# Keep-warm matmuls on the tensor engine in the start-up and the first two pipeline trips

A Trainium2 kernel in raw Bass, reviewed for correctness before it was run.

## The reference

~~~python
import numpy as np
import jax
import jax.numpy as jnp
def _softmax(x, axis=-1):
    return jax.nn.softmax(x, axis=axis)
def _gelu(x):
    return jax.nn.gelu(x, approximate=True)
def _silu(x):
    return jax.nn.silu(x)
def _sigmoid(x):
    return jax.nn.sigmoid(x)
def _layernorm(x, axis=-1, eps=1e-05):
    m = jnp.mean(x, axis=axis, keepdims=True)
    v = jnp.var(x, axis=axis, keepdims=True)
    return (x - m) / jnp.sqrt(v + eps)
def _scatter_add(tgt, idx, src, axis=0):
    return tgt.at[idx].add(src)
def _segment_sum(src, seg, n):
    return jax.ops.segment_sum(src, seg, n)
kernel_name = 'mk_seq_preln_d1_jaxref_r8_710799'
def setup_inputs(seed: int=0):
    np.random.seed(seed)
    _w = jnp.asarray
    def _L0_attn_setup():
        import jax, jax.numpy as jnp
        import numpy as np
        CHUNK = 32
        def _l2norm(x):
            return x * jax.lax.rsqrt(jnp.sum(x * x, -1, keepdims=True) + 1e-06)
        def _short_conv(x, w):
            K = w.shape[-1]
            L = x.shape[1]
            xp = jnp.pad(x, ((0, 0), (K - 1, 0), (0, 0)))
            y = sum((xp[:, t:t + L, :] * w[:, t] for t in range(K)))
            return jax.nn.silu(y)
        def _fir_conv(x, w):
            B, L, H, D = x.shape
            K = w.shape[-1]
            xf = x.reshape(B, L, H * D).transpose(0, 2, 1)
            wf = w.reshape(H * D, 1, K)
            y = jax.lax.conv_general_dilated(xf, wf, (1,), [(K - 1, 0)], feature_group_count=H * D, dimension_numbers=('NCH', 'OIH', 'NCH'))
            return y.transpose(0, 2, 1).reshape(B, L, H, D)
        def _delta_rule(q, k, v, beta, chunk=CHUNK):
            B, H, L, Dk = q.shape
            Dv = v.shape[-1]
            pad = -L % chunk
            if pad:
                q, k, v = (jnp.pad(t, ((0, 0), (0, 0), (0, pad), (0, 0))) for t in (q, k, v))
                beta = jnp.pad(beta, ((0, 0), (0, 0), (0, pad)))
            Lp = L + pad
            n = Lp // chunk
            q = _l2norm(q)
            k = _l2norm(k)
            v = v * beta[..., None]
            kb = k * beta[..., None]
            resh = lambda t: t.reshape(B, H, n, chunk, -1)
            q, k, v, kb = map(resh, (q, k, v, kb))
            tri = jnp.triu(jnp.ones((chunk, chunk), bool))
            tri_s = jnp.triu(tri, 1)
            A = jnp.where(tri, 0.0, -jnp.einsum('bhncd,bhnmd->bhncm', kb, k))
            for i in range(1, chunk):
                A = A.at[..., i, :i].add(jnp.einsum('...j,...jk->...k', A[..., i, :], A[..., :, :i]))
            T = A + jnp.eye(chunk, dtype=A.dtype)
            u = T @ v
            w = T @ kb
            def step(S, inp):
                qi, ki, ui, wi = inp
                attn = jnp.where(tri_s, 0.0, qi @ jnp.swapaxes(ki, -1, -2))
                u_i = ui - wi @ S
                o = qi @ S + attn @ u_i
                S = S + jnp.swapaxes(ki, -1, -2) @ u_i
                return (S, o)
            S0 = jnp.zeros((B, H, Dk, Dv), q.dtype)
            blocks = lambda t: jnp.moveaxis(t, 2, 0)
            S, out = jax.lax.scan(step, S0, (blocks(q), blocks(k), blocks(u), blocks(w)))
            out = jnp.moveaxis(out, 0, 2).reshape(B, H, Lp, Dv)[:, :, :L]
            return (out, S)
        key = jax.random.key(seed)
        B, L, D, H = (2, 256, 128, 4)
        Dv = D // H
        ks = jax.random.split(key, 16)
        nrm = lambda k, s, sc: jax.random.normal(k, s, jnp.float32) * sc
        gate_in_dim = D + 2 * H * 4
        hid = 2 * D
        return {'hidden_states': nrm(ks[0], (B, L, D), 1.0), 'Wq': nrm(ks[1], (D, D), D ** (-0.5)), 'Wk': nrm(ks[2], (D, D), D ** (-0.5)), 'Wv': nrm(ks[3], (D, D), D ** (-0.5)), 'Wb': nrm(ks[4], (H, D), D ** (-0.5)), 'qconv_w': nrm(ks[5], (D, 4), 0.5), 'kconv_w': nrm(ks[6], (D, 4), 0.5), 'vconv_w': nrm(ks[7], (D, 4), 0.5), 'fir_short_w': jnp.zeros((H, Dv, 3)).at[..., -1].set(1.0) + nrm(ks[8], (H, Dv, 3), 0.02), 'fir_long_w': jnp.zeros((H, Dv, 63)).at[..., -1].set(1.0) + nrm(ks[9], (H, Dv, 63), 0.02), 'gate_w1': nrm(ks[10], (hid, gate_in_dim), gate_in_dim ** (-0.5)), 'gate_b1': jnp.zeros((hid,), jnp.float32), 'gate_w2': nrm(ks[11], (H * 4, hid), hid ** (-0.5)), 'log_temp': jnp.zeros((H,), jnp.float32), 'base_bias': jnp.zeros((H, 4)).at[:, 3].set(2.0), 'floor_raw': jnp.full((H, 4), float(np.log(0.5)), jnp.float32), 'onorm_w': jnp.ones((Dv,), jnp.float32), 'Wo': nrm(ks[12], (D, D), D ** (-0.5))}
    _L0_attn_in = _L0_attn_setup()
    def _L0_ffn_setup():
        import jax, jax.numpy as jnp
        import numpy as np
        B, S, H, I, E, K = (2, 256, 128, 256, 8, 2)
        key = jax.random.key(seed)
        k1, k2, k3, k4, k5 = jax.random.split(key, 5)
        scale_h = 1.0 / np.sqrt(H)
        scale_i = 1.0 / np.sqrt(I)
        return {'x': jax.random.normal(k1, (B, S, H), dtype=jnp.float32), 'Wg': jax.random.normal(k2, (H, E), dtype=jnp.float32) * scale_h, 'W11': jax.random.normal(k3, (E, H, I), dtype=jnp.float32) * scale_h, 'W12': jax.random.normal(k4, (E, H, I), dtype=jnp.float32) * scale_h, 'W2': jax.random.normal(k5, (E, I, H), dtype=jnp.float32) * scale_i}
    _L0_ffn_in = _L0_ffn_setup()
    _d = {'L0_attn_hidden_states': _L0_attn_in['hidden_states'], 'L0_attn_Wq': _L0_attn_in['Wq'], 'L0_attn_Wk': _L0_attn_in['Wk'], 'L0_attn_Wv': _L0_attn_in['Wv'], 'L0_attn_Wb': _L0_attn_in['Wb'], 'L0_attn_qconv_w': _L0_attn_in['qconv_w'], 'L0_attn_kconv_w': _L0_attn_in['kconv_w'], 'L0_attn_vconv_w': _L0_attn_in['vconv_w'], 'L0_attn_fir_short_w': _L0_attn_in['fir_short_w'], 'L0_attn_fir_long_w': _L0_attn_in['fir_long_w'], 'L0_attn_gate_w1': _L0_attn_in['gate_w1'], 'L0_attn_gate_b1': _L0_attn_in['gate_b1'], 'L0_attn_gate_w2': _L0_attn_in['gate_w2'], 'L0_attn_log_temp': _L0_attn_in['log_temp'], 'L0_attn_base_bias': _L0_attn_in['base_bias'], 'L0_attn_floor_raw': _L0_attn_in['floor_raw'], 'L0_attn_onorm_w': _L0_attn_in['onorm_w'], 'L0_attn_Wo': _L0_attn_in['Wo'], 'L0_ffn_Wg': _L0_ffn_in['Wg'], 'L0_ffn_W11': _L0_ffn_in['W11'], 'L0_ffn_W12': _L0_ffn_in['W12'], 'L0_ffn_W2': _L0_ffn_in['W2']}
    _x0 = _d['L0_attn_hidden_states']
    _d['L0_attn_hidden_states'] = jax.random.normal(jax.random.fold_in(jax.random.key(seed), 1), (8, 256, 128), dtype=_x0.dtype)
    del _x0
    return _d
def reference(L0_attn_hidden_states, L0_attn_Wq, L0_attn_Wk, L0_attn_Wv, L0_attn_Wb, L0_attn_qconv_w, L0_attn_kconv_w, L0_attn_vconv_w, L0_attn_fir_short_w, L0_attn_fir_long_w, L0_attn_gate_w1, L0_attn_gate_b1, L0_attn_gate_w2, L0_attn_log_temp, L0_attn_base_bias, L0_attn_floor_raw, L0_attn_onorm_w, L0_attn_Wo, L0_ffn_Wg, L0_ffn_W11, L0_ffn_W12, L0_ffn_W2):
    def _L0_attn_ref(hidden_states, Wq, Wk, Wv, Wb, qconv_w, kconv_w, vconv_w, fir_short_w, fir_long_w, gate_w1, gate_b1, gate_w2, log_temp, base_bias, floor_raw, onorm_w, Wo):
        import jax, jax.numpy as jnp
        import numpy as np
        CHUNK = 32
        def _l2norm(x):
            return x * jax.lax.rsqrt(jnp.sum(x * x, -1, keepdims=True) + 1e-06)
        def _short_conv(x, w):
            K = w.shape[-1]
            L = x.shape[1]
            xp = jnp.pad(x, ((0, 0), (K - 1, 0), (0, 0)))
            y = sum((xp[:, t:t + L, :] * w[:, t] for t in range(K)))
            return jax.nn.silu(y)
        def _fir_conv(x, w):
            B, L, H, D = x.shape
            K = w.shape[-1]
            xf = x.reshape(B, L, H * D).transpose(0, 2, 1)
            wf = w.reshape(H * D, 1, K)
            y = jax.lax.conv_general_dilated(xf, wf, (1,), [(K - 1, 0)], feature_group_count=H * D, dimension_numbers=('NCH', 'OIH', 'NCH'))
            return y.transpose(0, 2, 1).reshape(B, L, H, D)
        def _delta_rule(q, k, v, beta, chunk=CHUNK):
            B, H, L, Dk = q.shape
            Dv = v.shape[-1]
            pad = -L % chunk
            if pad:
                q, k, v = (jnp.pad(t, ((0, 0), (0, 0), (0, pad), (0, 0))) for t in (q, k, v))
                beta = jnp.pad(beta, ((0, 0), (0, 0), (0, pad)))
            Lp = L + pad
            n = Lp // chunk
            q = _l2norm(q)
            k = _l2norm(k)
            v = v * beta[..., None]
            kb = k * beta[..., None]
            resh = lambda t: t.reshape(B, H, n, chunk, -1)
            q, k, v, kb = map(resh, (q, k, v, kb))
            tri = jnp.triu(jnp.ones((chunk, chunk), bool))
            tri_s = jnp.triu(tri, 1)
            A = jnp.where(tri, 0.0, -jnp.einsum('bhncd,bhnmd->bhncm', kb, k))
            for i in range(1, chunk):
                A = A.at[..., i, :i].add(jnp.einsum('...j,...jk->...k', A[..., i, :], A[..., :, :i]))
            T = A + jnp.eye(chunk, dtype=A.dtype)
            u = T @ v
            w = T @ kb
            def step(S, inp):
                qi, ki, ui, wi = inp
                attn = jnp.where(tri_s, 0.0, qi @ jnp.swapaxes(ki, -1, -2))
                u_i = ui - wi @ S
                o = qi @ S + attn @ u_i
                S = S + jnp.swapaxes(ki, -1, -2) @ u_i
                return (S, o)
            S0 = jnp.zeros((B, H, Dk, Dv), q.dtype)
            blocks = lambda t: jnp.moveaxis(t, 2, 0)
            S, out = jax.lax.scan(step, S0, (blocks(q), blocks(k), blocks(u), blocks(w)))
            out = jnp.moveaxis(out, 0, 2).reshape(B, H, Lp, Dv)[:, :, :L]
            return (out, S)
        B, L, D = hidden_states.shape
        H = log_temp.shape[0]
        P = 4
        q = _short_conv(hidden_states @ Wq.T, qconv_w).reshape(B, L, H, -1)
        k = _short_conv(hidden_states @ Wk.T, kconv_w).reshape(B, L, H, -1)
        v = _short_conv(hidden_states @ Wv.T, vconv_w).reshape(B, L, H, -1)
        beta = jax.nn.sigmoid(hidden_states @ Wb.T)
        tr = lambda t: jnp.swapaxes(t, 1, 2)
        delta, _S = _delta_rule(tr(q), tr(k), tr(v), jnp.swapaxes(beta, 1, 2))
        delta = jnp.swapaxes(delta, 1, 2)
        short = _fir_conv(v, fir_short_w)
        longp = _fir_conv(v, fir_long_w)
        paths = (short, longp, delta, v)
        def stats(p):
            m = p.mean(-1)
            va = p.var(-1)
            return jnp.stack([m, va], -1).reshape(B, L, H * 2)
        gate_in = jnp.concatenate([hidden_states] + [stats(p) for p in paths], -1)
        hmid = jax.nn.gelu(gate_in @ gate_w1.T + gate_b1, approximate=False)
        logits = hmid @ gate_w2.T + base_bias.reshape(-1)
        temp = jax.nn.softplus(log_temp) + 0.0001
        logits = logits.reshape(B, L, H, P) / temp[None, None, :, None]
        probs = jax.nn.softmax(logits, -1)
        floor_val = 0.05 * jax.nn.sigmoid(floor_raw)
        probs = jnp.maximum(probs, floor_val)
        probs = probs / probs.sum(-1, keepdims=True)
        out = sum((probs[..., i, None] * p for i, p in enumerate(paths)))
        out = out * jax.lax.rsqrt(jnp.mean(out * out, -1, keepdims=True) + 1e-05) * onorm_w
        return out.reshape(B, L, -1) @ Wo.T
    def _L0_ffn_ref(x, Wg, W11, W12, W2):
        import jax, jax.numpy as jnp
        import numpy as np
        B, S, H, I, E, K = (2, 256, 128, 256, 8, 2)
        gate_scores = jax.nn.softmax(x @ Wg, axis=-1)
        topk_scores, topk_idx = jax.lax.top_k(gate_scores, K)
        topk_scores = topk_scores / (topk_scores.sum(-1, keepdims=True) + 1e-08)
        gate = jnp.einsum('bsh,ehi->bsei', x, W11)
        value = jnp.einsum('bsh,ehi->bsei', x, W12)
        fused = gate * jax.nn.sigmoid(gate) * value
        expert_out = jnp.einsum('bsei,eih->bseh', fused, W2)
        gathered = jnp.take_along_axis(expert_out, topk_idx[..., None], axis=2)
        out = jnp.sum(topk_scores[..., None] * gathered, axis=2)
        return out
    x = L0_attn_hidden_states
    x = x + _L0_attn_ref(_layernorm(x, axis=-1), L0_attn_Wq, L0_attn_Wk, L0_attn_Wv, L0_attn_Wb, L0_attn_qconv_w, L0_attn_kconv_w, L0_attn_vconv_w, L0_attn_fir_short_w, L0_attn_fir_long_w, L0_attn_gate_w1, L0_attn_gate_b1, L0_attn_gate_w2, L0_attn_log_temp, L0_attn_base_bias, L0_attn_floor_raw, L0_attn_onorm_w, L0_attn_Wo)
    x = x + _L0_ffn_ref(_layernorm(x, axis=-1), L0_ffn_Wg, L0_ffn_W11, L0_ffn_W12, L0_ffn_W2)
    return x
_drawn_inputs = setup_inputs
def setup_inputs(seed=0):
    import zlib
    import numpy as np
    out = dict(_drawn_inputs(seed))
    spreads = {'L0_attn_gate_b1': (0.0, 0.513),
     'L0_attn_log_temp': (0.0, 1.69),
     'L0_attn_floor_raw': (-0.6931471824645996, 0.6),
     'L0_attn_onorm_w': (1.0, 0.2)}
    factors = {'L0_attn_fir_short_w': 4.611}
    for name, (base, spread) in spreads.items():
        noise = np.random.default_rng([zlib.crc32(name.encode()), seed]).standard_normal(out[name].shape)
        drawn = base * np.exp(spread * noise) if base else spread * noise
        out[name] = jnp.asarray(drawn.astype(out[name].dtype))
    for name, factor in factors.items():
        out[name] = (out[name] * factor).astype(out[name].dtype)
    return out
~~~

## The kernel before

This version passed the check below.

Parts that the change does not touch are left out, as marked.

~~~python
from contextlib import ExitStack
import concourse.bass as bass
from concourse import mybir
F32 = mybir.dt.float32
F32R = mybir.dt.float32r
ALU = mybir.AluOpType
ACT = mybir.ActivationFunctionType
AX = mybir.AxisListType
P = 128
B, L, D = 8, 256, 128
H, DH = 4, 32
C = 32
NPAIR = B // 2
TOK = 2 * L
NT = TOK // P
M = TOK // C
NC = L // C
HB = C // 2
KS, KL = 3, 63
LAGS = 3
NP = 4
HID = 256
E, FF = 8, 256
FC = FF // P
A1_VEC, A2_VEC, MIX_VEC, A1_POOL, B_VEC = 6, 22, 5, 28, 16
ONES_READY, PADS_READY, ALL_CONSTS = 1, 7, 33
WARM = 18
FIR_FIRST = 20
def gv(*halves):
    return [(what, i) for i in halves for what in ("gate", "sig", "value", "fuse")]
def y(e):
    return [("y", e), ("add", e)]
def dgv(i):
    return [(what, i) for what in ("dgate", "dsig", "dvalue")]
START = [("t16t", 0), ("conv", 0), ("mix0", 1), ("t16", 0), ("y_out", 0), *dgv(10), ("mix1", 1), ("dfuse", 10),
         ("k_silu", 0), ("conv", 1), *dgv(11), ("mix2", 1), ("mix_sq", 1), ("dy", 4), ("dfuse", 11), ("scale0", 1),
         ("t32", 0), ("t32_add", 0), ("vb", 0), ("moved", 0), ("dadd", 4), *dgv(12), ("w", 0), ("w_out", 0),
         ("k_hc", 0), ("dy", 5), ("dfuse", 12), ("scale1", 1), ("conv", 2), *dgv(13), ("dadd", 5), ("out", 1),
         ("dfuse", 13)]
SCAN = [[("ln_cen", 1), ("ln_sq", 1), ("dy", 6), *dgv(14), ("dadd", 6), ("ln_var", 1), ("conv", 3)],
        [("dfuse", 14), *dgv(15), ("ln_out", 1), ("dfuse", 15)], [("x2t", 1), ("dy", 7), ("dadd", 7)],
        [("q_silu", 0), ("q_hc", 0), ("qk_sq", 0), ("norms", 0)],
        [("router", 1), ("beta", 0), ("tanh", 0), ("beta_hc", 0), ("dstore", 0)],
        [("gate", 0), ("sig", 0), ("value", 0), ("fuse", 0)],
        [("gate", 1), ("sig", 1), ("value", 1), ("fuse", 1), ("norm", 0), ("gate", 2)],
        [("sig", 2), ("value", 2), ("gate", 3), ("fuse", 2)], [("g", 0), ("weigh", 0)], [("g", 1), ("mask", 0)],
        [("sig", 3), ("value", 3), ("fuse", 3), ("centre", 0), ("square", 0)],
        [("y", 0), ("add", 0), ("centre", 3), ("spread", 0)], [("gate", 4), ("sig", 4), ("value", 4), ("fuse", 4)],
        [("gate", 5), ("square", 3), ("sig", 5), ("value", 5), ("spread", 3)], [("fuse", 5)],
        [("gate", 6), ("centre", 1), ("sig", 6), ("value", 6), ("square", 1)]]
TAIL = [("delta", 0), ("fuse", 6), ("centre", 2), ("spread", 1), ("square", 2), ("y", 1), ("gate", 7), ("sig", 7),
        ("value", 7), ("hidden_x", 0), ("spread", 2), ("fuse", 7), ("stats", 0), ("gate", 8), ("sig", 8),
        ("gelu_set", 0), ("hidden_s", 0), ("add", 1), ("value", 8), ("y", 2), ("gelu", 0), ("exp_set", 0), ("fuse", 8),
        ("logits", 0), ("add", 2), ("y", 3), ("gate", 9), ("exp_in", 0), ("exp", 0), ("sig", 9), ("value", 9),
        ("softmax", 0), ("fuse", 9), ("add", 3)]
rest = [("fir", channel) for channel in range(FIR_FIRST, DH)]
for items in SCAN[:-1]:
    if rest and not any(what == "g" for what, _ in items):
        items.append(rest.pop(0))
assert not rest
SCAN[6].append(("split", 0))
SCAN[9].append(("reload", 0))
SCAN[12].append(("split", 1))
LAST_TAIL = TAIL + [("mix0", 0), ("gate", 10), ("sig", 10), ("value", 10), ("mix1", 0), ("fuse", 10), ("gate", 11),
                    ("sig", 11), ("value", 11), ("mix2", 0), ("mix_sq", 0), ("y", 4), ("fuse", 11), ("gate", 12),
                    ("sig", 12), ("value", 12), ("scale0", 0), ("add", 4), ("fuse", 12), ("y", 5), ("gate", 13),
                    ("sig", 13), ("value", 13), ("add", 5), ("scale1", 0), ("fuse", 13)]
ALONE = [("out", 1), ("dgate", 14), ("dsig", 14), ("dvalue", 14), ("ln_cen", 1), ("ln_sq", 1), ("dy", 6),
         ("dfuse", 14), ("dgate", 15), ("dsig", 15), ("dvalue", 15), ("ln_var", 1), ("dadd", 6), ("dfuse", 15),
         ("ln_out", 1), ("x2t", 1), ("dy", 7), ("dadd", 7), ("dstore", 0), ("router", 1), ("weigh", 0), *gv(0, 1, 2, 3)]
for expert in range(E):
    ALONE += [*y(expert), *gv(*(i for i in (2 * expert + 4, 2 * expert + 5) if i < E * FC))]
PATHS = (0, 3, 1, 2)
def build(nc, x, early, taps_row, late, toep_in, w11, w12, w2, out):
    ctx = ExitStack()
    with ctx:
        def sb(name, *shape):
            return ctx.enter_context(nc.sbuf_tensor(name, [P, *shape], F32))
        def sem(name):
            return ctx.enter_context(nc.semaphore(name))
        def parts(room, *widths):
            at = 0
            for w in widths:
                yield room[:, at:at + w]
                at += w
        x_sb = sb("x_sb", 2 * B, D)
        xnp = sb("xnp", B, KS + L)
        v_hc = sb("v_hc", B, 2 + NC, DH)
        short_hc = sb("short_hc", B * NC, DH)
        long_hc = sb("long_hc", B * NC, DH)
        toep_room = sb("toep_room", DH * LAGS * C)
        toep = toep_room[:, :].rearrange("p (c k) -> p c k", c=DH)
        early_sb = sb("early_sb", D + H + KS)
        wv_sb, wb_sb, fs_sb = parts(early_sb, D, H, KS)
        late_sb = sb("late_sb", 3 * D + 2 * HID + 2 + 2 * H * NP + E + 2 * NP + 2)
        (wq_sb, wk_sb, wo_sb, w1x, w1s, b1_sb, w2r, wg_sb, bias_hc, floor_hc, logt, on_sb) = parts(
            late_sb, D, D, D, HID, HID, 2, 2 * H * NP, E, NP, NP, 1, 1)
        taps_room = sb("taps_room", 3 * 4 * D)
        taps = taps_room[:, :].rearrange("p (k j d) -> p k j d", k=3, j=4)
        wqc, wkc, wvc = sb("wqc", 4, D), sb("wkc", 4, D), sb("wvc", 4, D)
        wbe = sb("wbe", H, C)
        w2e = sb("w2e", 2, H, C)
        w11_sb, w12_sb = sb("w11_sb", E, FF), sb("w12_sb", E, FF)
        w11_lo, w12_lo = sb("w11_lo", E, FF), sb("w12_lo", E, FF)
        w2_sb = sb("w2_sb", E * FC, D)
        temp, table_out = sb("temp", 4), sb("table_out", 2 * NPAIR)
        ones, ident = sb("ones", P), sb("ident", P)
        neg_low = sb("neg_low", DH)
        keep_up = sb("keep_up", DH)
        off_up = sb("off_up", DH)
        mh = sb("mh", 64)
        id16 = sb("id16", HB, HB)
        before, after = sb("before", E, E), sb("after", E, E)
        st = sb("st", 3, 2 * B)
        v_room = sb("v_room", 4 * TOK + 8)
        vf = [v_room[:, (TOK + 4) * k:(TOK + 4) * (k + 1)].rearrange("p (b l) -> p b l", b=2) for k in range(2)]
        sf = [v_room[:, TOK * k + 8:TOK * k + TOK + 8].rearrange("p (b l) -> p b l", b=2) for k in (2, 3)]
        qf, kf, tb = sb("qf", M, C), sb("kf", M, C), sb("tb", M, C)
# ... lines 119 to 127 left out
        a_it, t_it, prod = sb("a_it", HB, HB), sb("t_it", HB, HB), sb("prod", HB * HB // 4)
        t16 = sb("t16", M, C)
        kn, q_t, attn_t = (taps_room[:, TOK * k:TOK * k + TOK].rearrange("p (m c) -> p m c", c=C) for k in range(3))
        vb = sb("vb", M, DH)
# ... lines 132 to 158 left out
        ps = [ctx.enter_context(nc.psum_tensor(f"ps{i}", [P, 512], F32)) for i in range(8)]
        GATE, VALUE, YB = (5, 0), (6, 1), 7
        FIR = (2, 3, 5, 6)
        a_d = nc.dram_tensor("a_d", [M, P, C], F32).ap()
        t_d = nc.dram_tensor("t_d", [M, P, C], F32).ap()
        names = """early_loaded late_loaded expert_loaded x_first_loaded x_rest_loaded zeros_ready consts_ready pool_consts
        toep_loaded t_zeroed w_scaled
        xn_ready xt_done xt_copied v_proj v_silu v_ready short_first short_ready ln_cen ln_sq ln_ms ln_rs
        fir_done long_ready temp_act temp_vec stats_zero
        q_done k_done beta_done q_silu k_silu b_tanh bt_ready qk_ready qk_squared ms_ready rn_ready beta_ready kq_ready
        kb_ready nbm_ready g_done a_ready attn_ready at_ready aoff_ready a_stored a_items t_items t_stored t16_loaded
# ... lines 170 to 176 left out
        s_ready = [sem(f"s_ready{n}") for n in range(NC - 1)]
        def freed(eng, name, value):
            if value > 0:
                eng.wait_ge(s[name], value)
        def chained(eng, name, t, total):
            count = [0]
# ... lines 183 to 190 left out
        def pipeline(body):
            for b in range(-1, NPAIR):
                of = [pair if 0 <= pair < NPAIR else None for pair in (b + 2, b + 1, b, b - 1)]
                body(*of)
        block = ctx.enter_context(nc.Block())
        x_d = x.rearrange("b (u p) d -> p (b u) d", p=P)
        out_d = out.rearrange("b (u p) d -> p (b u) d", p=P)
        def mixed(t, b, last):
            return t if not last else None if t is None else b
        PARTS = (slice(0, NT), slice(NT, 2 * B))
        @block.sync
        def _(sp):
# ... lines 203 to 210 left out
            def first(u):
# ... lines 212 to 218 left out
                if u == 0:
                    sp.wait_ge(s["zeros_ready"], 1)
                    sp.dma_start(t_d.rearrange("m p j -> p m j"), t16[:, :, :]).then_inc(s["t_zeroed"], 16)
                    sp.wait_ge(s["t_zeroed"], 16)
                sp.wait_ge(s["t_items"], u + 1)
# ... lines 224 to 229 left out
                sp.wait_ge(s["t_stored"], u * 32 + 32)
                sp.dma_start(t16[:, :, :], t_d.rearrange("m p j -> p m j")).then_inc(s["t16_loaded"], 16)
            first(0)
            sp.wait_ge(s["v_ready"], NPAIR)
# ... lines 234 to 238 left out
        def _(pool):
            count = [0]
            def link(ins):
                count[0] += 1
                ins.then_inc(s["pool_consts"], 1)
                pool.wait_ge(s["pool_consts"], count[0])
            link(pool.memset(ones[:], 1.0))
            link(pool.memset(mh[:], -0.5))
            for z in (xnp[:, :, 0:KS], v_hc[:, :, 0:2, :], vf[0][:, :, 0:2], vf[1][:, :, 0:2]):
                link(pool.memset(z, 0.0))
            link(pool.affine_select(out=ident[:], in_=ones[:], compare_op=ALU.is_equal, fill=0.0, base=0,
                                    pattern=[[-1, P]], channel_multiplier=1))
            pool.memset(t16[:], 0.0).then_inc(s["zeros_ready"], 1)
            def ln_power(g):
                pool.wait_ge(s["ln_ms"], g + 1)
                part = PARTS[g]
                pool.tensor_tensor(st[:, 2, part], st[:, 1, part], mh[:, part], ALU.pow).then_inc(s["ln_rs"], 1)
            ln_power(0)
            for z, v in ((neg_low, -1.0), (keep_up, 1.0), (off_up, 1.0), (before, 1.0), (after, 1.0), (id16, 1.0),
                         (w2e, 0.0)):
                link(pool.memset(z[:], v))
            for h in range(H):
# ... lines 261 to 267 left out
                link(pool.affine_select(out=off_up[q, :], in_=off_up[q, :], compare_op=ALU.is_ge, fill=0.0,
                                        base=-HB, pattern=[[1, C]], channel_multiplier=0))
            link(pool.affine_select(out=before[:], in_=before[:], compare_op=ALU.is_gt, fill=0.0, base=0,
                                    pattern=[[1, E], [-1, E]], channel_multiplier=0))
            link(pool.affine_select(out=after[:], in_=after[:], compare_op=ALU.is_gt, fill=0.0, base=0,
# ... lines 273 to 281 left out
            def first(u):
# ... lines 283 to 295 left out
                for j in range(1, HB - 1):
# ... lines 297 to 301 left out
                    if j < HB - 2:
                        chain(ins)
                    else:
                        ins.then_inc(s["t_items"], 1)
                chain.end()
# ... lines 307 to 309 left out
            def body(u, t, b, c):
                if b is not None and t is not None:
                    mix_norm(b)
                if b is not None:
                    pool.wait_ge(s["b_ms"], b + 1)
                    pool.tensor_tensor(st2[:, 2, :], st2[:, 1, :], mh[:, 0:NT], ALU.pow).then_inc(s["b_rs"], 1)
                if u is not None:
                    norms(u)
                    first(u)
                if u is None and t is not None:
                    mix_norm(t)
            norms(0)
# ... lines 322 to 325 left out
        def bank_of(p, i):
            return i % 2 if two_banks(p, i) else 0
        def units_before(p, i):
            same = [p * E * FC + i - j for j in range(1, p * E * FC + i + 1)]
            same = [g for g in same if bank_of(*divmod(g, E * FC)) == bank_of(p, i)]
            return same[0] + 1 if same else 0
        def out_bank(p, e):
            return (YB, 2)[e % 2] if p == NPAIR - 1 else YB
        OUT_AFTER, X2T_AFTER = 6, 7
        @block.tensor
        def _(pe):
            def heads(bank, col, n, lhs, rhs, **kw):
                for h in range(H):
                    q = slice(C * h, C * h + C)
                    ins = pe.matmul(bank[q, col:col + n], lhs(q), rhs(q), skip_group_check=True, **kw)
                return ins
            def chunks(ms, bank, n, lhs, rhs):
                for m in ms:
                    ins = heads(bank(m), n * m % 512, n, lambda q: lhs(q, m), lambda q: rhs(q, m),
                                start=True, stop=True)
                return ins
            def held():
                pe.wait_ge(s["pool_consts"], PADS_READY)
            pe.wait_ge(s["pool_consts"], ONES_READY)
            for _ in range(WARM):
                pe.matmul(ps[7][:, 0:P], ones[:], ones[:], start=True, stop=True)
            pe.wait_ge(s["pool_consts"], PADS_READY)
            def turn(i):
# ... lines 354 to 379 left out
            def project_beta(u):
                pe.wait_ge(s["w_scaled"], 9)
                pe.wait_ge(s["k_silu"], u + 1)
                pe.matmul(ps[1][:, :], wbe[:, :, :], xnp[:, bass.ds(u * 2, 2), KS:KS + L],
                          start=True, stop=True).then_inc(s["beta_done"], 1)
            def scores(u1, half):
                if half == 0:
# ... lines 387 to 416 left out
            for c in range(FIR_FIRST):
                long_filter(c)
            pe.wait_ge(s["long_ready"], 2)
            def expert_product(bank, high, low, i):
                cols = (slice(None), i // FC, slice(P * (i % FC), P * (i % FC) + P))
                for k, (a, c) in enumerate(((high, x2_hi), (low, x2_hi), (high, x2_lo))):
                    ins = pe.matmul(bank[:, :], a[cols].bitcast(F32R), c[:, :].bitcast(F32R), start=(k == 0), stop=(k == 2))
                return ins
            def body(u, t, b, c):
                u1 = None if u is None else u + 1
                (t1, t_16) = (None, None) if t is None else (t + 1, t * 16 + 16)
                def gate(i, p=b):
                    if p is None:
                        return
                    if i == 0:
                        pe.wait_ge(s["w_split"], 4)
                        pe.wait_ge(s["x2_split"], p * 2 + 2)
                    elif u is not None and two_banks(p, i) and not two_banks(p, i - 1):
                        pe.wait_ge(s["attn_ready"], u + 1)
                    freed(pe, "sg_ready", units_before(p, i))
                    expert_product(ps[GATE[bank_of(p, i)]], w11_sb, w11_lo, i).then_inc(s["gate_done"], 1)
                def value(i, p=b):
                    if p is None:
                        return
                    freed(pe, "fu_ready", units_before(p, i))
                    expert_product(ps[VALUE[bank_of(p, i)]], w12_sb, w12_lo, i).then_inc(s["val_done"], 1)
                def down(e, p=b):
                    if p is None:
                        return
                    pe.wait_ge(s["fu_ready"], p * E * FC + FC * e + FC)
                    yb = ps[out_bank(p, e)]
                    if e == 0:
                        pe.wait_ge(s["r_in"], p + 1)
                    if e == OUT_AFTER and p < NPAIR - 1:
                        pe.wait_ge(s["x1_ready"], p + 2)
                    if e == X2T_AFTER and p < NPAIR - 1:
                        pe.wait_ge(s["x2t_ready"], p + 2)
                    freed(pe, "acc_done", p * E + e - (p == NPAIR - 1 and e > 0))
                    for j in range(NT):
                        for f in range(FC):
                            ins = pe.matmul(yb[:, P * j:P * j + P], fu[:, e % 2, f, P * j:P * j + P],
                                            w2_sb[:, FC * e + f, :], start=(f == 0), stop=(f == FC - 1))
                    ins.then_inc(s["y2_done"], 1)
                def later(step):
                    return lambda i: step(i, c)
                def g_half(half):
                    if u is not None:
                        scores(u1, half)
                def fir(c):
                    if b is None:
                        long_filter(c)
                def hidden_x(_):
                    if t is not None:
                        pe.wait_ge(s["delta_ready"], t + 1)
                        for k in range(2):
                            pe.matmul(ps[2 + k][:, :], w1x[:, P * k:P * k + P], xnp[:, bass.ds(t * 2, 2), KS:KS + L],
                                      start=True, stop=False)
                def hidden_s(_):
                    if t is not None:
                        pe.wait_ge(s["stats_ready"], t + 1)
                        for k in range(2):
                            pe.matmul(ps[2 + k][:, :], w1s[:, P * k:P * k + P],
                                      stats_t[:, :, :].rearrange("p m t -> p (m t)"),
                                      start=False, stop=True).then_inc(s["hmid_done"], 1)
                def logits(_):
                    if t is not None:
                        pe.wait_ge(s["hm_ready"], t * 2 + 2)
                        for k in range(2):
                            ins = pe.matmul(ps[4][:, :], w2e[:, k, :, :].rearrange("p h j -> p (h j)"), hm[:, k, :],
                                            start=(k == 0), stop=(k == 1))
                        ins.then_inc(s["lg_done"], 1)
                def output(_):
                    if b is not None:
                        if c is not None:
                            pe.wait_ge(s["acc_done"], c * E + OUT_AFTER)
                        pe.wait_ge(s["ot_ready"], b + 1)
                        for j in range(NT):
                            ins = pe.matmul(ps[YB][:, P * j:P * j + P], o_t[:, P * j:P * j + P], wo_sb,
                                            start=True, stop=True)
                        ins.then_inc(s["wo_done"], 1)
                def project_qk(part):
                    if u is not None:
                        conv(u, part)
                def beta_out(_):
                    if u is not None:
                        project_beta(u)
                def t16_off(_):
                    if t is not None:
                        held()
                        freed(pe, "ex_in", t)
                        pe.wait_ge(s["aoff_ready"], t1)
                        pe.wait_ge(s["t16_loaded"], t_16)
                        chunks(range(M), lambda m: ps[4], 32, lambda q, m: a_off_t[q, m, :],
                               lambda q, m: t16[q, m, :]).then_inc(s["y_done"], 1)
                def t32(_):
                    if t is not None:
                        held()
                        pe.wait_ge(s["y_ready"], t1)
                        pe.wait_ge(s["t16t_ready"], t1)
                        chunks(range(M), lambda m: ps[2], 32, lambda q, m: y_sb[q, m, :],
                               lambda q, m: t16_t[q, m, :]).then_inc(s["t32_done"], 1)
                def w(_):
                    if t is not None:
                        held()
                        pe.wait_ge(s["t32_ready"], t1)
                        pe.wait_ge(s["kb_ready"], t1)
                        chunks(range(M), lambda m: ps[3], 32, lambda q, m: kb[q, m, :],
                               lambda q, m: t32_t[q, m, :]).then_inc(s["w_done"], 1)
                def x2t_turn(_):
                    if b is not None:
                        pe.wait_ge(s["xn2_ready"], b + 1)
                        if c is not None:
                            pe.wait_ge(s["acc_done"], c * E + X2T_AFTER)
                        for j in range(NT):
                            ins = pe.transpose(ps[YB][:, P * j:P * j + P], cen2[:, j, :], ident[:, :])
                        ins.then_inc(s["x2t_done"], 1)
                def router(_):
                    if b is not None:
                        pe.wait_ge(s["expert_loaded"], 16)
                        pe.wait_ge(s["x2t_ready"], b + 1)
                        freed(pe, "acc_done", b * E)
                        for j in range(NT):
                            ins = pe.matmul(ps[YB][:, E * j:E * j + E], x2t[:, P * j:P * j + P], wg_sb,
                                            start=True, stop=True)
                        ins.then_inc(s["r_done"], 1)
                steps = {"gate": gate, "value": value, "y": down, "g": g_half, "fir": fir, "hidden_x": hidden_x,
                         "hidden_s": hidden_s, "logits": logits, "out": output, "conv": project_qk, "beta": beta_out,
                         "t16": t16_off, "t32": t32, "w": w, "x2t": x2t_turn, "router": router,
                         "dgate": later(gate), "dvalue": later(value), "dy": later(down)}
                def run(items):
                    for what, i in items:
                        if what in steps:
                            steps[what](i)
                if t is None:
                    return run(ALONE)
                run(START)
                for n in range(NC):
                    if t is not None:
                        held()
                        if n == 0:
                            pe.wait_ge(s["w_ready"], t1)
                            pe.wait_ge(s["vb_ready"], t1)
                            pe.wait_ge(s["moved"], t1)
                        else:
                            pe.wait_ge(s_ready[n - 1], t1)
                        for k in range(2):
                            m = k * NC + n
                            ins = heads(ps[4], DH * k, DH, lambda q: t32_t[q, m, :], lambda q: vb[q, m, :],
                                        start=True, stop=(n == 0))
                            if n:
                                ins = heads(ps[4], DH * k, DH, lambda q: wneg_t[q, m, :], lambda q: s_sb[q, k, :],
                                            start=False, stop=True)
                        ins.then_inc(s["u_done"], 1)
                    run(SCAN[2 * n])
                    if t is not None:
                        held()
                        pe.wait_ge(u_ready[n], t1)
                        if n < NC - 1:
                            for k in range(2):
                                m = k * NC + n
                                ins = heads(ps[3], DH * k, DH, lambda q: kn[q, m, :], lambda q: u_sb[q, k, :],
                                            start=(n == 0 and k == 0), stop=(n == NC - 2))
                            ins.then_inc(s["s_done"], 1)
                        for k in range(2):
                            m = k * NC + n
                            if n:
                                heads(ps[2], DH * m, DH, lambda q: q_t[q, m, :], lambda q: s_sb[q, k, :],
                                      start=True, stop=False)
                            ins = heads(ps[2], DH * m, DH, lambda q: attn_t[q, m, :], lambda q: u_sb[q, k, :],
                                        start=(n == 0), stop=True)
                        ins.then_inc(s["o_done"], 1)
                    run(SCAN[2 * n + 1])
                run(TAIL if u is not None else LAST_TAIL)
            pipeline(body)
        @block.scalar
        def _(act):
# ... lines 593 to 644 left out
            def long_out(c):
                act.wait_ge(s["fir_done"], c + 1)
                act.activation(long_hc[:, :, 8 * c:8 * c + 8].rearrange("p m c -> p c m"),
                               ps[FIR[c]][:, :].rearrange("p (c m) -> p c m", c=8), ACT.Copy).then_inc(s["long_ready"], 1)
            for c in range(FIR_FIRST // 8):
                long_out(c)
            def body(u, t, b, c):
                def gate(i, p=b):
                    if p is None:
                        return
# ... lines 655 to 657 left out
                def reload(_):
                    if b is None:
                        act.wait_ge(s["w_split"], 2)
                        act.dma_start(raw, w12.rearrange("e d f -> d e f")).then_inc(s["raw_loaded"], 16)
                def fir(c):
                    if b is None and c % 8 == 7:
                        long_out(c // 8)
                def delta(_):
# ... lines 666 to 679 left out
                def table(k, function):
                    def step(_):
                        if t is not None:
                            act.activation(table_out[:, 2 * t + k:2 * t + k + 1], ones[:, 0:1], function)
                    return step
                def exp_in(_):
# ... lines 686 to 699 left out
                def beside(step):
                    return lambda _: step(u) if u is not None else None
                def tanh(_):
                    if u is not None:
# ... lines 704 to 721 left out
                def router(_):
                    if b is not None:
                        act.wait_ge(s["r_in"], b + 1)
                        act.activation(rt[:, :, :], rs[:, :, :], ACT.Exp).then_inc(s["r_ex"], 1)
                steps = {"reload": reload, "sig": gate, "fir": fir, "delta": delta, "square": square, "gelu": hidden, "exp": exp_in, "gelu_set": table(0, ACT.Gelu), "exp_set": table(1, ACT.Exp),
                         "mix_sq": mix_sq, "moved": moved, "k_silu": beside(k_silu), "q_silu": beside(q_silu),
                         "qk_sq": beside(qk_squares), "tanh": tanh, "y_out": y_out, "w_out": w_out, "ln_sq": ln_sq,
                         "x2t": x2t_out, "router": router, "dsig": lambda i: gate(i, c),
                         "dstore": lambda _: store(c)}
                def run(items):
                    for what, i in items:
                        if what in steps:
                            steps[what](i)
                def store(p):
                    if p is not None:
                        act.wait_ge(s["acc_done"], p * E + E)
                        act.dma_start(out_d[:, bass.ds(p * NT, NT), :], x1_two[p % 2][:, :, :]).then_inc(s["out_stored"], 16)
                if t is None:
                    run(ALONE)
                    return store(b)
                run(START)
                for n in range(NC):
                    if t is not None:
# ... lines 745 to 747 left out
                        act.activation(u_sb[:, :, :], ps[4][:, 0:2 * DH].rearrange("p (b d) -> p b d", b=2),
                                       ACT.Copy).then_inc(u_ready[n], 1)
                    run(SCAN[2 * n])
                    if t is not None and n < NC - 1:
                        act.wait_ge(s["s_done"], t * (NC - 1) + n + 1)
                        if n:
                            act.wait_ge(s["o_done"], t * NC + n + 1)
                        act.activation(s_sb[:, :, :], ps[3][:, 0:2 * DH].rearrange("p (b d) -> p b d", b=2),
                                       ACT.Copy).then_inc(s_ready[n], 1)
                    run(SCAN[2 * n + 1])
                run(TAIL if u is not None else LAST_TAIL)
            pipeline(body)
            act.wait_ge(s["out_stored"], 16 * NPAIR)
        @block.vector
        def _(dve):
# ... lines 763 to 838 left out
            def masks(u, chain):
                dve.wait_ge(s["nbm_ready"], u + 1)
                for k in range(2):
# ... lines 842 to 845 left out
                    if k == 0:
                        chain(ins)
                    else:
                        ins.then_inc(s["a_ready"], 1)
                dve.wait_ge(s["a_ready"], u + 1)
                dve.transpose(flat(a_t[:, :, :]), flat(a_hc[:, :, :])).then_inc(s["at_ready"], 1)
                for k in range(2):
# ... lines 853 to 855 left out
                    if k == 0:
                        chain(ins)
                    else:
                        ins.then_inc(s["attn_ready"], 1)
                chain.end()
            def inverse():
# ... lines 862 to 864 left out
                for j in range(1, HB - 1):
# ... lines 866 to 870 left out
                    if j < HB - 2:
                        chain(ins)
                    else:
                        ins.then_inc(s["t_items"], 1)
                chain.end()
# ... lines 876 to 905 left out
            def body(u, t, b, c):
# ... lines 907 to 914 left out
                def weigh(_):
# ... lines 916 to 930 left out
                    chain_b(dve.tensor_tensor(cmp[:, :, :, :].rearrange(fl), cmp[:, :, :, :].rearrange(fl),
                                              before[:, :, :].rearrange("p e f -> p (e f)").unsqueeze(1).to_broadcast(bc),
                                              ALU.mult))
                    chain_b(dve.tensor_tensor(cmq[:, :, :, :].rearrange(fl), cmq[:, :, :, :].rearrange(fl),
# ... lines 935 to 944 left out
                    chain_b.end()
                def value(i, p=b):
                    if p is None:
                        return
# ... lines 949 to 952 left out
                    dve.tensor_tensor(fu[:, e % 2, f, :], sg[:, i % 2, :], ps[VALUE[bank_of(p, i)]][:, :],
                                      ALU.mult).then_inc(s["fu_ready"], 1)
                def down(e, p=b):
                    if p is None:
                        return
# ... lines 958 to 978 left out
                def centre(p):
                    if t is None:
                        return
                    if p in (1, 3):
                        dve.wait_ge(s["long_ready"], 4 if p == 1 else 3)
                    if p == 2:
                        dve.wait_ge(s["delta_ready"], t + 1)
# ... lines 986 to 1022 left out
                def mix(part):
                    def step(last):
# ... lines 1025 to 1031 left out
                        if part < 2:
                            chain_m[last](ins)
                        else:
                            chain_m[last](dve.tensor_tensor(pcen[:, 0:2, :, :], pcen[:, 0:2, :, :], pcen[:, 2:4, :, :],
                                                              ALU.add))
# ... lines 1037 to 1059 left out
                def t16t(_):
                    if t is not None:
                        dve.wait_ge(s["t16_loaded"], t * 16 + 16)
                        dve.transpose(flat(t16_t[:, :, :]), flat(t16[:, :, :])).then_inc(s["t16t_ready"], 1)
                def v_beta(_):
                    if t is not None:
# ... lines 1066 to 1075 left out
                def beside(step, *more):
                    return lambda _: step(u, *more) if u is not None else None
                def beta_hc(_):
                    if u is not None:
# ... lines 1080 to 1087 left out
                def ln_var(_):
                    if b is not None:
                        dve.wait_ge(s["b_sq"], b + 1)
                        chain_b(dve.tensor_reduce(st2[:, 1, :], sq2[:, :, :], AX.X, ALU.add))
                        dve.tensor_scalar(st2[:, 1, :], st2[:, 1, :], 1.0 / D, 1e-5, ALU.mult, ALU.add).then_inc(s["b_ms"], 1)
                def ln_out(_):
                    if b is not None:
                        dve.wait_ge(s["b_rs"], b + 1)
# ... lines 1096 to 1113 left out
                def parts_of(k):
                    if b is None:
# ... lines 1116 to 1119 left out
                        dve.tensor_tensor(low[:, :, :].bitcast(F32R), raw, high[:, :, :],
                                          ALU.subtract).then_inc(s["w_split"], 1)
                steps = {"split": parts_of, "fuse": value, "add": down, "norm": norm, "mask": masked, "weigh": weigh, "centre": centre,
                         "spread": spread, "stats": stats_out, "exp_in": exp_in, "softmax": softmax, "mix0": mix(0),
                         "mix1": mix(1), "mix2": mix(2), "scale0": mean_square, "scale1": scale, "out": output,
                         "t16t": t16t, "vb": v_beta, "t32_add": t32_add, "k_hc": beside(k_hc), "q_hc": beside(q_hc),
                         "norms": beside(norms, first if u is not None else None), "beta_hc": beta_hc, "ln_cen": ln_cen,
                         "ln_var": ln_var, "ln_out": ln_out, "x2t": x2_parts, "router": router,
                         "dfuse": lambda i: value(i, c), "dadd": lambda e: down(e, c)}
                def run(items):
                    for what, i in items:
                        steps.get(what, lambda _: None)(i)
# ... lines 1132 to 1138 left out
_OUT = (B, L, D)
def kernel(**inputs):
# ... lines 1141 to 1150 left out
    late = np.concatenate([a["Wq"].T, a["Wk"].T, a["Wo"].T, w1[:D], w1s, a["gate_b1"].reshape(2, P).T,
                           a["gate_w2"].T.reshape(2, P, H * NP).transpose(1, 0, 2).reshape(P, 2 * H * NP), a["Wg"],
                           heads(a["base_bias"]), heads(a["floor_raw"]), heads(a["log_temp"]),
                           np.tile(a["onorm_w"], H).reshape(P, 1)], axis=1)
# ... lines 1155 to 1162 left out
    for name, v in laid:
        v = np.ascontiguousarray(v)
        arrays[f"in_{name}"] = v
        args.append(nc.dram_tensor(f"in_{name}", v.shape, mybir.dt.from_np(v.dtype), kind="ExternalInput").ap())
    args.append(nc.dram_tensor("out_y", _OUT, F32, kind="ExternalOutput").ap())
# ... lines 1168 to 1171 left out
~~~

## The change

The tensor engine's clock drops to half rate when the array idles, and the first two trips have idle gaps because no, or only one, pair of expert work fills them. The change lengthens the opening warm-up from 18 to 27 matmuls. It also adds a `warm` step that multiplies `ones` by `ones` a few times just before steps that wait for other engines: `t16`, `w`, `ln_out`, `hidden_x`, `hidden_s` and `logits`. The results are thrown away, in bank 7 on the first trip and in bank 6 on the second, after the long filter has released its banks.

~~~diff
--- before.py
+++ after.py
@@ -23,9 +23,9 @@
 E, FF = 8, 256
 FC = FF // P
 A1_VEC, A2_VEC, MIX_VEC, A1_POOL, B_VEC = 6, 22, 5, 28, 16
 ONES_READY, PADS_READY, ALL_CONSTS = 1, 7, 33
-WARM = 18
+WARM = 27
 FIR_FIRST = 20
 def gv(*halves):
     return [(what, i) for i in halves for what in ("gate", "sig", "value", "fuse")]
 def y(e):
@@ -52,8 +52,15 @@
         ("value", 7), ("hidden_x", 0), ("spread", 2), ("fuse", 7), ("stats", 0), ("gate", 8), ("sig", 8),
         ("gelu_set", 0), ("hidden_s", 0), ("add", 1), ("value", 8), ("y", 2), ("gelu", 0), ("exp_set", 0), ("fuse", 8),
         ("logits", 0), ("add", 2), ("y", 3), ("gate", 9), ("exp_in", 0), ("exp", 0), ("sig", 9), ("value", 9),
         ("softmax", 0), ("fuse", 9), ("add", 3)]
+def warmed(items, before):
+    out = []
+    for item in items:
+        if item in before:
+            out.append(("warm", before[item]))
+        out.append(item)
+    return out
 rest = [("fir", channel) for channel in range(FIR_FIRST, DH)]
 for items in SCAN[:-1]:
     if rest and not any(what == "g" for what, _ in items):
         items.append(rest.pop(0))
@@ -69,8 +76,11 @@
          ("dfuse", 14), ("dgate", 15), ("dsig", 15), ("dvalue", 15), ("ln_var", 1), ("dadd", 6), ("dfuse", 15),
          ("ln_out", 1), ("x2t", 1), ("dy", 7), ("dadd", 7), ("dstore", 0), ("router", 1), ("weigh", 0), *gv(0, 1, 2, 3)]
 for expert in range(E):
     ALONE += [*y(expert), *gv(*(i for i in (2 * expert + 4, 2 * expert + 5) if i < E * FC))]
+START = warmed(START, {("t16", 0): 9, ("w", 0): 5})
+TAIL = warmed(TAIL, {("hidden_x", 0): 8, ("hidden_s", 0): 2, ("logits", 0): 2})
+SCAN[1] = warmed(SCAN[1], {("ln_out", 1): 5})
 PATHS = (0, 3, 1, 2)
 def build(nc, x, early, taps_row, late, toep_in, w11, w12, w2, out):
     ctx = ExitStack()
     with ctx:
@@ -464,8 +474,13 @@
                         scores(u1, half)
                 def fir(c):
                     if b is None:
                         long_filter(c)
+                def warm(n):
+                    if b is None or c is None:
+                        pe.wait_ge(s["long_ready"], 2 if t == 0 and b is None else 4)
+                        for _ in range(n):
+                            pe.matmul(ps[7 if b is None else 6][:, 0:P], ones[:], ones[:], start=True, stop=True)
                 def hidden_x(_):
                     if t is not None:
                         pe.wait_ge(s["delta_ready"], t + 1)
                         for k in range(2):
@@ -538,9 +553,9 @@
                         for j in range(NT):
                             ins = pe.matmul(ps[YB][:, E * j:E * j + E], x2t[:, P * j:P * j + P], wg_sb,
                                             start=True, stop=True)
                         ins.then_inc(s["r_done"], 1)
-                steps = {"gate": gate, "value": value, "y": down, "g": g_half, "fir": fir, "hidden_x": hidden_x,
+                steps = {"gate": gate, "value": value, "y": down, "warm": warm, "g": g_half, "fir": fir, "hidden_x": hidden_x,
                          "hidden_s": hidden_s, "logits": logits, "out": output, "conv": project_qk, "beta": beta_out,
                          "t16": t16_off, "t32": t32, "w": w, "x2t": x2t_turn, "router": router,
                          "dgate": later(gate), "dvalue": later(value), "dy": later(down)}
                 def run(items):
~~~

## The check

The check is the build for the chip, then a run in the instruction-level simulator with its race detector on. The run must end, and the outputs must be finite and agree with the reference within bounds. The ways it can end:

A. it passes
B. a data race: two accesses to the same memory (SBUF, PSUM or DRAM) that nothing orders, a PSUM bank conflict among them
C. a semaphore race: a wait that different increments can meet, or an increment or clear that is not ordered with a wait and can change what the wait sees
D. deadlock or hang: instructions wait on each other for ever, whether the build finds the cycle, the simulator stops, or the run times out
E. NaN or inf turns up in an output or on the way
F. wrong values: finite, but they differ from the reference by more than the check allows
G. a read of memory that was never written or still holds another tile's data, or an access out of bounds
H. the build refuses the kernel: no space, an operand or instruction that the hardware rules do not allow, or a check of the builder such as low-precision accumulation
I. the chip stops the program with an error

## The review, before the run

**Which trips run it.** `pipeline` calls `body(u, t, b, c)` as (1,0,None,None), (2,1,0,None), (3,2,1,0), (None,3,2,1), (None,None,3,2). The guard `if b is None or c is None` lets `warm` run on the first two. Both take `TAIL`, since `u` is not None. `LAST_TAIL` was built from the old `TAIL`, and `ALONE` has no warm items.

**List building (safe).** Every key given to `warmed` exists in its list. `SCAN[1]` is rebuilt after its `fir` item was appended. The scalar `run` tests `what in steps` and the vector `run` uses a default, so both skip `"warm"`.

**Waits (safe).** `long_ready` reaches 2 before the pipeline and 4 when the scalar engine reaches `fir` 31 in `SCAN[13]` of trip one. The second trip's wait for 4 is met, so there is no deadlock. `warm` increments nothing, so no semaphore count moves.

**First trip, `ps[7]` (safe in the code shown).** `down`, `output`, `x2t_turn` and `router` do nothing while `b` and `c` are None. The next visible writer is `out` on trip two, on the same engine. The omitted `turn` and `conv` banks cannot be checked, but the prologue passes `long_ready >= 2` first.

**Second trip, START and `SCAN[1]`, `ps[6]` (safe).** The last reader was `long_out(3)`, covered by `long_ready >= 4`. The `d*` steps have `c` None. `value(0)` first writes the bank in `SCAN[5]`, later on the same engine.

**Accumulation bits (safe).** A `start=True` write clears the bits of its own bank only. The group open between `hidden_x` and `hidden_s` is in `ps[2]` and `ps[3]`. `expert_product` closes its group before it returns.

**Second trip, TAIL, `ps[6]` (least trusted).** Here b=0, so the expert products are live. `VALUE = (6, 1)`, and `bank_of` gives bank 0, which is `ps[6]`, to every even half and to any half outside `two_banks`.

Around `logits` the list order is `("value", 8), ("y", 2), …, ("fuse", 8), ("warm", 2), ("logits", 0)`. The tensor engine's sequence is:
- `value(8)` writes all 512 columns of `ps[6]`, because 8 is even whatever `two_banks` says.
- `down(2)` waits for `fu_ready >= 6` and `acc_done >= 2`. The latter means `add` 1, and hence `fuse` 7, is done on the vector engine. It says nothing of `fuse` 8.
- `warm(2)` waits for `long_ready >= 4`, long since met, and writes `ps[6][:, 0:P]`.
- Only afterwards does `logits` wait for `hm_ready`.

The vector engine reads that bank in `dve.tensor_tensor(fu[...], sg[...], ps[VALUE[bank_of(p, i)]][:, :], ALU.mult)`. The warm write would need `fu_ready >= 9`, and no wait before it supplies that. The write and the read are therefore unordered in one bank.

The eight matmuls before `hidden_x` have the same trouble earlier. They follow `value(7)`. With two banks, `ps[6]` holds half 6, and the waits reach only `fu_ready >= 6`, while `fuse` 6 makes it 7. With one bank, half 7 itself has just been written there. The `delta_ready` wait comes after the warm matmuls. The warm before `hidden_s` has no `fu_ready` wait of its own either.

The Trainium skill's PSUM page says a tensor-engine write and a vector read in one bank and quadrant at once is a collision that the hardware does not arbitrate. If the write lands before the read, 128 of the 512 tokens' values become 128.0, which would be finite wrong output. The race detector should report the unordered pair first.

**Numerics otherwise.** Nothing else changes. `ones` is ready before the first warm-up through `ONES_READY`.

Chances: A 4, B 88, C 1, D 1, E 1, F 4, G 0.5, H 0.3, I 0.2.

Forecast: B

## The result

The version failed with a data race.

~~~text
PsumBankConflict: PSUM bank conflict (core 0): DVE READ(ps6) and the earlier PE WRITE(ps6) both use PSUM bank 6, partitions 0-31, and nothing orders them: the earlier instruction is PE instruction #1777 and engine DVE is only synchronized with PE instructions through #1764. Two engines may not access one 2048-byte PSUM bank within the same 32-partition quadrant at the same time, reads included and whether or not their bytes overlap (here partitions 0-127 on PE and 0-127 on DVE): the bank is one single-ported RAM per partition and the hardware does not arbitrate. On trn2 the NEFF runs to completion and NRT reports TRAINIUM_NC_ERROR_TYPE_PSUM_COLLISION (NRT_EXEC_COMPLETED_WITH_ERR, code 1004), a colliding read can return corrupted data and a colliding Activation or DVE write is mostly dropped; measured for every pairing of a PE write, an Activation read or write and a DVE read or write in one block, clean across quadrants and across banks. Order the two with a semaphore wait, or put them on different banks. (neuron-cc's scheduler fences such pairs, in a pass concourse does not run; Tile serializes the accesses to each PSUM bank.)
Prior Instruction I-2353 :  PE Matmult out=[dt.float32@ps6_set:[[512, 128], [1, 128]]] in=[dt.float32@ones_set:[[128, 128], [1, 128]], dt.float32@ones_set:[[128, 128], [1, 128]]] start_tensor_calc=True stop_tensor_calc=True tile_size=(128, 128) tile_position=(0, 0) 
Current Instruction I-5405 : DVE TensorTensor wait:S[y2_done]>=2 out=[dt.float32@v_room_set+1024:[[2056, 128], [1, 512]]] in=[dt.float32@toep_room_set+2048:[[3072, 128], [1, 512]], dt.float32@ps6_set:[[512, 128], [1, 512]]] op=AluOpType.mult  update:S[fu_ready]++1
~~~

## The repair

A later version passed the same check. Against the failing version:

~~~diff
--- before.py
+++ after.py
@@ -71,21 +71,21 @@
 LAST_TAIL = TAIL + [("mix0", 0), ("gate", 10), ("sig", 10), ("value", 10), ("mix1", 0), ("fuse", 10), ("gate", 11),
                     ("sig", 11), ("value", 11), ("mix2", 0), ("mix_sq", 0), ("y", 4), ("fuse", 11), ("gate", 12),
                     ("sig", 12), ("value", 12), ("scale0", 0), ("add", 4), ("fuse", 12), ("y", 5), ("gate", 13),
                     ("sig", 13), ("value", 13), ("add", 5), ("scale1", 0), ("fuse", 13)]
 ALONE = [("out", 1), ("dgate", 14), ("dsig", 14), ("dvalue", 14), ("ln_cen", 1), ("ln_sq", 1), ("dy", 6),
          ("dfuse", 14), ("dgate", 15), ("dsig", 15), ("dvalue", 15), ("ln_var", 1), ("dadd", 6), ("dfuse", 15),
          ("ln_out", 1), ("x2t", 1), ("dy", 7), ("dadd", 7), ("dstore", 0), ("router", 1), ("weigh", 0), *gv(0, 1, 2, 3)]
 for expert in range(E):
     ALONE += [*y(expert), *gv(*(i for i in (2 * expert + 4, 2 * expert + 5) if i < E * FC))]
-START = warmed(START, {("t16", 0): 9, ("w", 0): 5})
-TAIL = warmed(TAIL, {("hidden_x", 0): 8, ("hidden_s", 0): 2, ("logits", 0): 2})
-SCAN[1] = warmed(SCAN[1], {("ln_out", 1): 5})
+START = warmed(START, {("t16", 0): (9, (0, 1)), ("w", 0): (5, (0, 1))})
+TAIL = warmed(TAIL, {("hidden_x", 0): (8, (0,)), ("hidden_s", 0): (2, (0,)), ("logits", 0): (2, (0,))})
+SCAN[1] = warmed(SCAN[1], {("ln_out", 1): (5, (1,))})
 PATHS = (0, 3, 1, 2)
 def build(nc, x, early, taps_row, late, toep_in, w11, w12, w2, out):
     ctx = ExitStack()
     with ctx:
         def sb(name, *shape):
             return ctx.enter_context(nc.sbuf_tensor(name, [P, *shape], F32))
         def sem(name):
             return ctx.enter_context(nc.semaphore(name))
         def parts(room, *widths):
@@ -469,20 +469,21 @@
                     ins.then_inc(s["y2_done"], 1)
                 def later(step):
                     return lambda i: step(i, c)
                 def g_half(half):
                     if u is not None:
                         scores(u1, half)
                 def fir(c):
                     if b is None:
                         long_filter(c)
-                def warm(n):
-                    if b is None or c is None:
+                def warm(what):
+                    n, pairs = what
+                    if t in pairs:
                         pe.wait_ge(s["long_ready"], 2 if t == 0 and b is None else 4)
                         for _ in range(n):
                             pe.matmul(ps[7 if b is None else 6][:, 0:P], ones[:], ones[:], start=True, stop=True)
                 def hidden_x(_):
                     if t is not None:
                         pe.wait_ge(s["delta_ready"], t + 1)
                         for k in range(2):
                             pe.matmul(ps[2 + k][:, :], w1x[:, P * k:P * k + P], xnp[:, bass.ds(t * 2, 2), KS:KS + L],
                                       start=True, stop=False)
~~~

## Why

**The fault.** The `warm` step picks its bank with `ps[7 if b is None else 6][:, 0:P]`. Its guard `if b is None or c is None` also lets it run on the second trip, `(u, t, b, c) = (2, 1, 0, None)`. On that trip pair 0's expert products are live, and `VALUE = (6, 1)` makes `ps[6]` the bank for value products whose `bank_of` is 0. The `warm` items placed in `TAIL` therefore write a bank that the vector engine still has to read.

**The reader.** The reported instruction is the multiply in the vector engine's `value`, `dve.tensor_tensor(fu[:, e % 2, f, :], sg[:, i % 2, :], ps[VALUE[bank_of(p, i)]][:, :], ...)`. It waits for `y2_done` to reach 2, the value that `down(1)` of pair 0 gives. Its output offset 1024 is two 512-element slots into `v_room`, which fits `e % 2 = 1, f = 0`, and so half 6 of pair 0. The lines that place `fu` and set the wait are left out, so this identification is a strong fit and not a proof. An even half is always in bank 0, so the operand `ps6` agrees.

**The writer.** The tensor engine's order at that point is `value` 6 at the end of `SCAN[15]`, then `y` 1, `gate` 7, `value` 7, the eight warm matmuls and `hidden_x`. The vector engine is synchronised with the tensor engine through #1764, which fits the last matmul of `y` 1. After it come three matmuls for `gate` 7 and three for `value` 7. If waits are not counted, the warm matmuls are #1771 to #1778; if one wait each for `gate` 7, `value` 7 and the warm step is counted, they are #1774 to #1781 (the left-out `two_banks` decides the exact number of waits). Both ranges contain #1777. The printed matmul has `ones` as both operands and writes 128 columns, so it can only be a warm matmul.

**What fails to order them.** Finishing half 6's multiply would raise `fu_ready` to 7.
- `down(1)` asks for `fu_ready >= 4`.
- If half 7 shared half 6's bank, `value(7)` would ask for 7 and the reported pair would be ordered. The report therefore suggests that half 7 was in the second bank, where `value(7)` asks for at most 6.
- `warm` itself waits only for `long_ready`, met on the first trip.
- `delta_ready` is waited for after the warm matmuls.

The tool calls the matmul the earlier access. In that order columns 0 to 127 of half 6's value product have become 128.0 before the multiply reads them, so data is lost as well as the bank being shared.

**The repair.** The items now carry the trips on which they run, and `if t in pairs:` replaces the old guard. The three `TAIL` entries get `(0,)`, so they run on the first trip only, where `b` is None and the bank is `ps[7]`. No warm matmul is left beside a live value product. This removes the conflicting writes; it does not silence the check.

`START` keeps `(0, 1)` and `SCAN[1]` gets `(1,)`. Those second-trip matmuls still go to `ps[6]`, before `value` 0 first writes it in `SCAN[5]`, and the passing run supports that. Dropping the `SCAN[1]` warm-up from the first trip has nothing to do with the fault, since it used `ps[7]`. `WARM = 27` stays and is unrelated.

**Not settled.** The run stopped at the first conflict. The warm matmuls before `hidden_s` and `logits` are unordered by the same reading of the code, but no message shows them. The size of the output error is not shown.

## On a chip

It can do harm on a chip. The tool message and the Trainium skill's PSUM page both say that a tensor-engine write and a vector read in one bank and quadrant at once are not arbitrated, end in status 1004 and can give the reader wrong data. By the code, even without overlap in time, a warm write that lands first replaces 128 columns of a value product with 128.0; which outcome a chip would show was not run.

## The review in hindsight

The review named the bank, the trip and the missing order. The deciding step was to ask what `ps[6]` holds on the second trip: "Here b=0, so the expert products are live." It then counted `fu_ready` against the waits before the warm steps ahead of `logits` and `hidden_x`.

The pair the tool reported fits the one in the sentence "With two banks, `ps[6]` holds half 6, and the waits reach only `fu_ready >= 6`, while `fuse` 6 makes it 7." The review gave it as a secondary case and led with the matmuls before `logits`, because half 8 is even and needs no assumption about `two_banks`. That lead argument holds by the code, but the eight matmuls before `hidden_x` come first in `TAIL`, so they were the likelier first report.

Its finding that the `START` and `SCAN[1]` warm matmuls are safe agrees with the repaired version, which keeps both on the second trip and passes.

## What to carry to other kernels

A matmul whose result is thrown away still writes PSUM, so it must not overwrite unread data, and it needs an order against other engines' accesses to the bank quadrants it writes, like any other write. When filler work is added to a software pipeline, list for each trip which steps are live and what its target bank holds at that place in the list. A wait met long before, such as one for an earlier phase's last read, does not cover readers that start later.
